# A change to a kernel

A Trainium2 kernel in raw Bass. Each change is traced through the code before it is run; then its result is given, and at the end why.

## The inputs

From the reference program:

~~~python
kernel_name = 'mk_hybrid_d2_jaxref_r8_9a4760'
~~~

The reference program's inputs, by name, type and shape:

~~~text
L0_attn_a_x: float32 [2, 512, 512]
L0_attn_a_Wq_d: float32 [512, 12]
L0_attn_a_bq_d: float32 [12]
L0_attn_a_W_qk: float32 [12, 128]
L0_attn_a_b_qk: float32 [128]
L0_attn_a_Wkv_d: float32 [512, 4]
L0_attn_a_bkv_d: float32 [4]
L0_attn_a_Wv_u: float32 [4, 512]
L0_attn_a_bv_u: float32 [512]
L0_attn_a_Wo: float32 [512, 512]
L0_attn_a_bo: float32 [512]
L0_attn_b_Wq: float32 [4096, 512]
L0_attn_b_Wkr: float32 [512, 512]
L0_attn_b_Wdk: float32 [512, 512]
L0_attn_b_Wupk: float32 [512, 512]
L0_attn_b_Wupv: float32 [1024, 512]
L0_attn_b_Wo: float32 [512, 4096]
L0_ffn_weight: float32 [512, 512]
L0_ffn_bias: float32 [512]
L0_ffn_lora_A: float32 [3, 16, 512]
L0_ffn_lora_B: float32 [3, 512, 16]
L0_ffn_lora_start_indices: int32 [4]
L1_attn_a_wq_a: float32 [192, 512]
L1_attn_a_q_norm_w: float32 [192]
L1_attn_a_wq_b: float32 [6144, 192]
L1_attn_a_wkv_a: float32 [128, 512]
L1_attn_a_kv_norm_w: float32 [64]
L1_attn_a_wkv_b: float32 [8192, 64]
L1_attn_a_wo: float32 [512, 4096]
L1_attn_b_qkv_w: float32 [512, 1536]
L1_attn_b_qkv_b: float32 [1536]
L1_attn_b_out_w: float32 [512, 512]
L1_attn_b_out_b: float32 [512]
L1_ffn_W_base: float32 [512, 512]
L1_ffn_b_base: float32 [512]
L1_ffn_W_router: float32 [8, 512]
L1_ffn_A: float32 [8, 16, 512]
L1_ffn_B: float32 [8, 512, 16]
~~~

## The kernel

This version passes the check below. Parts that the changes do not touch are left out, as marked.

~~~python
from contextlib import ExitStack
import numpy as np
import concourse.bass as bass
from concourse import mybir
F32 = mybir.dt.float32
F32R = mybir.dt.float32r
BF16 = mybir.dt.bfloat16
I32 = mybir.dt.int32
U16 = mybir.dt.uint16
U32 = mybir.dt.uint32
ALU = mybir.AluOpType
ACT = mybir.ActivationFunctionType
AX = mybir.AxisListType
P = 128
BATCH, SEQ, DIM = 2, 512, 512
TILES = BATCH * SEQ // P
QT = SEQ // P
KT = DIM // P
HEADS = 32
LN_EPS = 1e-5
def mm3(pe, out, lhs, rhs, start, stop):
    pe.matmul(out, lhs[0], rhs[0], start=start, stop=False)
    pe.matmul(out, lhs[1], rhs[0], start=False, stop=False)
    return pe.matmul(out, lhs[0], rhs[1], start=False, stop=stop)
def pair(hi, lo, *idx):
    return hi[idx], lo[idx]
class Names:
# ... lines 28 to 30 left out
    def sb(self, name, shape, dt=F32):
        return self.ctx.enter_context(self.nc.sbuf_tensor(f"{self.prefix}_{name}", shape, dt))
    def early(self, name, shape, dt=F32):
        with self.nc.sbuf_tensor(f"{self.prefix}_{name}", shape, dt) as buffer:
            return buffer
    def ps(self, name, shape, dt=F32):
        return self.ctx.enter_context(self.nc.psum_tensor(f"{self.prefix}_{name}", shape, dt))
    def sem(self, name):
        self.sems.append(self.nc.alloc_semaphore(f"{self.prefix}_{name}"))
        return self.sems[-1]
# ... lines 41 to 43 left out
class Norm:
    def __init__(self, n, name, banks, turned=None, xn=None):
# ... lines 46 to 50 left out
        self.turned = [n.ps(f"{name}_turned{i}", [P, KT, P]) for i in range(banks)] if turned is None else turned
        self.s_stats, self.s_aggr, self.s_std, self.s_rstd, self.s_offset = [
            n.sem(f"{name}_{k}") for k in ("stats", "aggr", "std", "rstd", "offset")]
        self.s_xn, self.s_turned, self.s_hi, self.s_lo = [
            n.sem(f"{name}_{k}") for k in ("xn", "turned", "hi", "lo")]
# ... lines 56 to 62 left out
    def factors(self, dve, t):
        dve.wait_ge(self.s_std, t + 1)
        dve.reciprocal(self.rstd[:, t:t + 1], self.std[:, t:t + 1]).then_inc(self.s_rstd, 1)
        dve.wait_ge(self.s_rstd, t + 1)
        dve.scalar_tensor_tensor(self.offset[:, t:t + 1], self.meanvar[:, t, 0:1], -1.0, self.rstd[:, t:t + 1],
                                 ALU.mult, ALU.mult).then_inc(self.s_offset, 1)
# ... lines 69 to 74 left out
    def turn(self, pe, m, t):
        banks = len(self.turned)
        pe.wait_ge(self.s_xn, t + 1)
        if t >= banks:
            pe.wait_ge(self.s_lo, t - banks + 1)
# ... lines 80 to 82 left out
    def hi(self, act, t, into):
        act.wait_ge(self.s_turned, t + 1)
        act.activation(into, self.turned[t % len(self.turned)][:, :, :], ACT.Copy).then_inc(self.s_hi, 1)
    def lo(self, dve, t, into, hi):
        dve.wait_ge(self.s_hi, t + 1)
        dve.tensor_tensor(into, self.turned[t % len(self.turned)][:, :, :], hi.bitcast(F32),
                          ALU.subtract).then_inc(self.s_lo, 1)
def ffn0_chain(nc, m, d, prefix, project=None):
    ADAPTERS, RANK = 3, 16
    filled = list(m.pre_count)
    AR = ADAPTERS * RANK
    with ExitStack() as ctx:
        n = Names(nc, ctx, prefix)
        bias, ones = n.sb("bias", [1, DIM]), n.sb("ones", [2, P])
# ... lines 97 to 115 stand in the diff
            w_of = lambda pre: pre[:, :].rearrange("p (k o) -> p k o", k=KT)
            w_hi = [w_of(m.pre_r[0]), n.sb("w_hi1", [P, KT, DIM], F32R)]
# ... lines 118 to 121 left out
        first, second = Norm(n, "first", banks), Norm(n, "second", banks)
        y = [n.ps(f"y{i}", [P, DIM]) for i in range(2)]
        s_load, s_ones, s_bias, s_blo, s_parts, s_y, s_x = [
# ... lines 125 to 127 left out
        def delta_bank(c):
            return (delta, y[0], y[1])[c][:, :] if c < 3 else delta[:, :]
        @block.sync
        def _(sp):
            sp.dma_start(bias[:, :], d["ffn0_bias"].unsqueeze(0)).then_inc(s_load, 16)
            if project:
# ... lines 134 to 142 stand in the diff
                sp.wait_ge(s_y, QT)
                m.prefetch(sp, 0, m.pre[0][:, 0:KT * 320].rearrange("p (k o) -> p k o", k=KT),
                           d["b1_down"].rearrange("(k p) o -> p k o", p=P))
        @block.gpsimd
        def _(pool):
            pool.memset(ones[:, :], 1.0).then_inc(s_ones, 1)
# ... lines 149 to 159 left out
        def tile_of(turned, t):
            return turned[:, t % 2, :, :]
# ... lines 162 to 164 left out
        def _(act):
            def bias_hi():
                act.wait_ge(s_ones, 1)
# ... lines 168 to 180 stand in the diff
                b, k = divmod(c, KT)
                act.wait_ge(s_merged, c + 1)
                act.activation(w_hi[b][:, k, :], merged[:, c % 2, :], ACT.Copy).then_inc(s_whi, 1)
            def first_hi(t):
                if t >= 2:
# ... lines 186 to 196 stand in the diff
                bias_hi()
                for i in range(TILES + 3):
                    if i >= 3:
                        second.hi(act, i - 3, final(m.xnT_hi, i - 3))
# ... lines 201 to 232 left out
        @block.vector
        def _(dve):
# ... lines 235 to 246 stand in the diff
                if c >= 2:
                    dve.wait_ge(s_wlo, c - 1)
                dve.tensor_tensor(merged[:, c % 2, :], fw[:, c % KT, :], delta_bank(c), ALU.add).then_inc(s_merged, 1)
            def merged_lo(c):
                b, k = divmod(c, KT)
                dve.wait_ge(s_whi, c + 1)
                dve.tensor_tensor(w_lo[b][:, k, :], merged[:, c % 2, :], w_hi[b][:, k, :].bitcast(F32),
                                  ALU.subtract).then_inc(s_wlo, 1)
            def add_first(t):
                dve.wait_ge(s_py, t + 1)
                dve.tensor_tensor(m.x[:, t, :], m.x[:, t, :], p_y[t % 2][:, :], ALU.add).then_inc(s_px, 1)
                dve.wait_ge(s_px, t + 1)
                first.statistics(dve, m, t)
            def add(t):
                dve.wait_ge(s_y, t + 1)
                dve.tensor_tensor(m.x[:, t, :], m.x[:, t, :], y[t % 2][:, :], ALU.add).then_inc(s_x, 1)
                dve.wait_ge(s_x, t + 1)
# ... lines 264 to 273 stand in the diff
                    if 2 <= i <= KT + 1:
                        merged_lo(KT + i - 2)
                    if i >= 3:
                        second.lo(dve, i - 3, final(m.xnT_lo, i - 3), final(m.xnT_hi, i - 3))
                    if 1 <= i <= TILES:
                        first.lo(dve, i - 1, tile_of(xT_lo, i - 1), tile_of(xT_hi, i - 1))
# ... lines 280 to 296 left out
            else:
# ... lines 298 to 303 left out
                for i in range(-1, TILES + 2):
# ... lines 305 to 310 left out
                    if i >= 2:
                        second.lo(dve, i - 2, final(m.xnT_lo, i - 2), final(m.xnT_hi, i - 2))
# ... lines 313 to 316 left out
        @block.tensor
        def _(pe):
# ... lines 319 to 345 stand in the diff
                if c >= 3:
                    pe.wait_ge(s_merged, 1 if c == 3 else c)
                pe.matmul(delta_bank(c), gated_a[:, b, bass.ts(k, P)], lora_b[:, :], start=True, stop=True).then_inc(
                    s_delta, 1)
            def linear(t):
# ... lines 351 to 361 left out
                pe.wait_ge(first.s_hi, t + 1)
# ... lines 363 to 366 left out
                pe.wait_ge(first.s_lo, t + 1)
                for k in range(KT):
                    pe.matmul(y[t % 2][:, :], xT_lo[:, t % 2, k, :], w_hi[b][:, k, :], start=False, stop=False)
                if t == 0:
                    pe.wait_ge(s_ones, 2)
# ... lines 372 to 402 left out
def ffn1_chain(nc, m, d, prefix, project=False):
# ... lines 404 to 406 left out
    HALF = TILES // 2
    AHEAD = 1 if project else 2
    filled = list(m.pre_count)
    with ExitStack() as ctx:
# ... lines 411 to 428 left out
        if project:
            pw = by_k(m.pre[0][:, :])
            pw_hi, pw_lo = n.sb("pw_hi", [P, KT, DIM], F32R), n.sb("pw_lo", [P, KT, DIM], F32R)
            tokT_hi, tokT_lo = n.sb("tokT_hi", [P, 2, KT, P], F32R), n.sb("tokT_lo", [P, 2, KT, P], F32R)
            p_turned, p_y = n.ps("p_turned", [P, KT, P]), n.ps("p_y", [P, DIM])
            s_pwhi, s_pwlo, s_pturned, s_phi, s_plo, s_py, s_px, s_w, s_stored = [
                n.sem(k) for k in ("p_whi", "p_wlo", "p_turned", "p_hi", "p_lo", "p_y", "p_x", "w", "stored")]
        first = Norm(n, "first", 1)
# ... lines 437 to 439 left out
        turned = n.ps("turned", [P, HALF, P])
        y = [n.ps(f"y{i}", [P, DIM]) for i in range(3)]
        s_whi, s_wlo, s_wahi, s_walo, s_wbhi, s_wblo = [n.sem(k) for k in ("whi", "wlo", "wahi", "walo", "wbhi", "wblo")]
# ... lines 443 to 472 left out
        def _(act):
            def first_weights_hi(k):
                act.activation(pw_hi[:, k, :], pw[:, k, :], ACT.Copy).then_inc(s_pwhi, 1)
# ... lines 476 to 538 left out
        def _(dve):
            def first_weights_lo(k):
                dve.wait_ge(s_pwhi, k + 1)
                dve.tensor_tensor(pw_lo[:, k, :], pw[:, k, :], pw_hi[:, k, :].bitcast(F32), ALU.subtract).then_inc(s_pwlo, 1)
# ... lines 543 to 626 left out
            def add(t):
# ... lines 628 to 813 left out
class Units:
# ... lines 815 to 821 left out
        self.turned = [n.ps(f"probsT_ps{i}", [P, QT, P]) for i in range(2)]
# ... lines 823 to 825 left out
            self.recip = n.sb("recip", [P, BATCH, QT, together])
# ... lines 827 to 835 left out
        self.s_scores, self.s_max, self.s_exp, self.s_recip, self.s_turned = [
            n.sem(k) for k in ("scores", "max", "exp", "recip", "turned")]
        self.s_scaled = [n.sem("scaled_even"), n.sem("scaled_odd")]
        self.s_copied = [n.sem("copied_even"), n.sem("copied_odd")]
        self.s_pv, self.s_fill, self.s_hi, self.s_lo = [n.sem(k) for k in ("pv", "fill", "outhi", "outlo")]
# ... lines 841 to 864 left out
    def turn(self, pe, m, i, u, qt):
# ... lines 866 to 907 left out
    def scale(self, eng, i, u, qt):
        eng.wait_ge(self.s_recip, done(i * self.per_turn + u))
        p = self.probs[:, u % 4, 0:self.keys(qt) * P]
        recip = self.recip[:, u % 4:u % 4 + 1]
# ... lines 912 to 923 left out
    def wait_slot(self, eng, i, u, fill):
        turn, h = divmod(u // self.per_batch - 2, self.batches)
        eng.wait_ge(self.s_fill, done(i * self.fills + fill["O", h] + turn * self.fills))
    def lo(self, dve, i, fill, into_lo, into_hi, full):
# ... lines 928 to 948 left out
    def hi(self, act, i, fill, into_hi, full):
        act.wait_ge(self.s_fill, done(i * self.fills + fill))
        act.activation(into_hi, full, ACT.Copy).then_inc(self.s_hi, 1)
class TwoPassUnits(Units):
    def __init__(self, n, fills, together, vdim, probsT_odd):
        self.fills, self.together, self.vdim, self.causal = fills, together, vdim, False
        self.by_query = [n.ps(f"by_query{i}", [P, SEQ]) for i in range(2)]
        self.by_key = [n.ps(f"by_key{i}", [P, SEQ]) for i in range(2)]
# ... lines 957 to 959 left out
        self.recip = n.sb("recip", [P, BATCH, QT, together])
# ... lines 961 to 963 left out
        self.s_scores, self.s_max, self.s_maxT, self.s_shifted, self.s_by_key, self.s_exp = [
            n.sem(k) for k in ("scores", "max", "maxT", "shifted", "by_key", "exp")]
        self.s_fill, self.s_lo, self.s_recip = [n.sem(k) for k in ("fill", "outlo", "recip")]
# ... lines 967 to 997 left out
    def shift(self, dve, i, b, queries):
        dve.wait_ge(self.s_maxT, done(i * BATCH + b))
        dve.tensor_tensor(self.shifted[:, b, :, :].rearrange("p t q -> p (t q)"),
                          self.maxT[:, :, :].rearrange("p t q -> p (t q)"), queries.bitcast(F32),
                          ALU.add).then_inc(self.s_shifted, 1)
    def exponential(self, act, i, b, u, fill):
        act.wait_ge(self.s_by_key, done(self.of(i, b, u)))
        act.wait_ge(self.s_fill, done(i * self.fills + fill - self.fills))
        act.activation(self.probsT[b][:, u // self.together, u % self.together, :, :].rearrange("p t q -> p (t q)"),
# ... lines 1007 to 1013 stand in the diff
    STEPS = TURNS * BATCH
    N = BATCH * SEQ
    NG, NU = 8, QT * G
# ... lines 1017 to 1019 left out
    for step in range(STEPS + 1):
# ... lines 1021 to 1028 left out
    with ExitStack() as ctx:
        n = Names(nc, ctx, prefix)
        down = m.pre[1][:, 0:KT * 2 * P].rearrange("p (k o) -> p k o", k=KT)
        down_hi = m.pre_r[1][:, KT * 2 * P:2 * KT * 2 * P].rearrange("p (k o) -> p k o", k=KT)
        down_lo = n.sb("down_lo", [P, KT, 2 * P], F32R)
# ... lines 1034 to 1041 stand in the diff
        lat_hi, lat_lo = n.sb("lat_hi", [P, N], F32R), n.sb("lat_lo", [P, N], F32R)
        key_part = n.sb("key_part", [P, N], F32R)
        keys = n.sb("keys", [P, N], F32R)
# ... lines 1045 to 1051 stand in the diff
        probsT = [n.sb("probsT", [P, QT, G, QT, P]), m.probsT_odd]
        zeros, s_zeros = n.sb("zeros", [P, P], BF16), n.sem("zeros")
        by_query = [n.ps(f"by_query{i}", [P, 2, SEQ]) for i in range(2)]
        by_key = [n.ps(f"by_key{i}", [P, SEQ]) for i in range(2)]
        aux, out = n.ps("aux", [P, QT, P]), n.ps("out", [P, QT, P])
# ... lines 1057 to 1063 left out
        s_x = [n.sem(f"x{t}") for t in range(TILES)]
        s_starts, s_gate, s_ident, s_const, s_eps = [n.sem(k) for k in ("starts", "gate", "ident", "const", "eps")]
# ... lines 1066 to 1076 stand in the diff
            def load_x(t):
                b, at = divmod(t, QT)
# ... lines 1079 to 1082 left out
            sp.dma_start(m.ident[:, :], d["ident"]).then_inc(s_ident, 16)
            load_x(1)
# ... lines 1085 to 1117 stand in the diff
        def _(act):
            act.wait_ge(s_eps, 1)
            for t in range(TILES + 1):
# ... lines 1121 to 1123 left out
                if t >= 1:
                    norm.hi(act, t - 1, m.xnT_hi[:, :, bass.ts(t - 1, P)])
                if t == 3:
                    act.wait_ge(s_load, 16 * LOADS)
# ... lines 1128 to 1135 stand in the diff
                               bias=down_bias[:, g % 2:g % 2 + 1]).then_inc(s_latev, 1)
            def split_latents(b):
                act.wait_ge(s_latev, 2 * (b + 1))
# ... lines 1139 to 1148 stand in the diff
                    act.wait_ge(s_q, step - 1)
                act.activation(query_part[:, step % 2, :], aux_flat, ACT.Copy, scale=row_kind[:, 2:3])\
                    .then_inc(s_qpart, 1)
            def exponential(step, u):
                kt, j = divmod(u, G)
# ... lines 1154 to 1158 left out
            def output(step):
# ... lines 1160 to 1162 left out
                act.activation(o_sb[:, step % 2, :, :], out[:, :, :], ACT.Copy).then_inc(s_osb, 1)
# ... lines 1164 to 1167 left out
            signed_queries(0)
            latents(3)
# ... lines 1170 to 1177 stand in the diff
                    if g >= 1 and 1 <= step <= STEPS:
                        exponential(step - 1, 2 * g - 2)
# ... lines 1180 to 1185 left out
        def _(dve):
# ... lines 1187 to 1202 left out
            def low_weights(at, lo, full, hi):
                dve.wait_ge(s_hi, at)
                dve.tensor_tensor(lo, full, hi.bitcast(F32), ALU.subtract).then_inc(s_lo, 1)
# ... lines 1206 to 1209 left out
            for t in range(TILES + 1):
# ... lines 1211 to 1214 left out
                if t >= 1:
                    norm.lo(dve, t - 1, m.xnT_lo[:, :, bass.ts(t - 1, P)], m.xnT_hi[:, :, bass.ts(t - 1, P)])
                if t == 4:
# ... lines 1218 to 1233 stand in the diff
            low_latents(0)
            mix_keys(0)
            def mix_queries(step):
                dve.wait_ge(s_qpart, step + 1)
                dve.scalar_tensor_tensor(queries[:, step % 2, :], aux_flat, row_kind[:, 3:4],
                                         query_part[:, step % 2, :].bitcast(F32), ALU.mult,
                                         ALU.add).then_inc(s_q, 1)
            def maximum(step, g):
                qt, a = divmod(g, 2)
                dve.wait_ge(s_by_query, NG * step + g + 1)
# ... lines 1244 to 1247 left out
            def shift(step):
# ... lines 1249 to 1251 left out
                dve.tensor_tensor(shifted[:, step % 2, :], aux_flat, queries[:, step % 2, :].bitcast(F32),
                                  ALU.add).then_inc(s_shifted, 1)
            def to_tokens(step):
# ... lines 1255 to 1267 stand in the diff
                        maximum(step, g)
                    if step == 0 and g == 0:
# ... lines 1270 to 1278 left out
        def _(pe):
            def latents(g, parts=range(KT)):
                pe.wait_ge(norm.s_lo, QT * (g // 2 + 1))
                if g >= 2:
                    pe.wait_ge(s_latev, g - 1)
                for k in parts:
                    last = mm3(pe, proj[g % 2], pair(down_hi, down_lo, slice(None), k, bass.ts(g % 2, P)),
                               pair(m.xnT_hi, m.xnT_lo, slice(None), k, bass.ts(g // 2, SEQ)),
# ... lines 1287 to 1298 stand in the diff
                    kind, step = fills[at]
# ... lines 1300 to 1306 stand in the diff
            def turn_maxima(step):
                pe.wait_ge(s_max, NG * (step + 1))
                aux_free(("M", step))
                for qt in range(QT):
                    last = pe.transpose(aux[:, qt, :], negmax[:, step % 2, qt, :], m.ident[:, :])
                last.then_inc(s_aux, 1)
            def scores(step, g):
                qt, a = divmod(g, 2)
                b = step % BATCH
                if NG * step + g >= 2:
                    pe.wait_ge(s_max, NG * step + g - 1)
                if g == 0:
                    pe.wait_ge(s_q, step + 1)
                    pe.wait_ge(s_kmix, 1 + min(step, 1))
                if step == 0 and g < 2:
                    pe.wait_ge(s_latev, 3 + g)
# ... lines 1323 to 1327 left out
            def scores_by_key(step, u):
                kt, j = divmod(u, G)
                b = step % BATCH
                if NU * step + u >= 2:
                    pe.wait_ge(s_exp, NU * step + u - 1)
# ... lines 1333 to 1345 stand in the diff
                              stop=first is not None)
            def times_v(step, kt):
                turn, b = divmod(step, BATCH)
                pe.wait_ge(s_exp, NU * step + G * (kt + 1))
# ... lines 1350 to 1357 stand in the diff
            def back_to_tokens(step):
                pe.wait_ge(s_osb, step + 1)
                aux_free(("T", step))
                for qt in range(QT):
                    last = pe.transpose(aux[:, qt, :], o_sb[:, step % 2, qt, :], m.ident[:, :])
                last.then_inc(s_aux, 1)
            pe.wait_ge(s_ident, 16)
            for t in range(TILES):
                norm.turn(pe, m, t)
                if t == 5:
                    pe.wait_ge(s_lo, 1)
# ... lines 1369 to 1371 left out
            latents(0, range(2, KT))
            latents(1)
# ... lines 1374 to 1380 stand in the diff
            for step in range(STEPS + 2):
                for g in range(NG):
# ... lines 1383 to 1389 left out
                    if after < NG * STEPS:
                        scores(after // NG, after % NG)
# ... lines 1392 to 1395 left out
                    if g in (4, 6) and 1 <= step <= STEPS:
                        times_v(step - 1, (g - 4) // 2)
# ... lines 1398 to 1404 stand in the diff
                        add_zeros()
                    if g == 5 and step >= 2:
                        back_to_tokens(step - 2)
def attn0b_block(nc, m, d, prefix):
    G, TURNS, HD, ROT = 4, 8, 128, 64
    filled = list(m.pre_count)
    PAIRS = 2
# ... lines 1412 to 1427 left out
        at, p = divmod(r, PAIRS)
        i, t = divmod(at, TILES)
        return at, i, t // QT, t % QT, p
    with ExitStack() as ctx:
# ... lines 1432 to 1452 left out
        negmax, sums, recip = [n.sb(k, [P, 2, PAIRS]) for k in ("negmax", "sums", "recip")]
# ... lines 1454 to 1458 left out
        turned = n.ps("turned", [P, PAIRS, QT, P])
# ... lines 1460 to 1464 left out
        s_proj, s_chi, s_clo, s_krot, s_kadd, s_phi, s_plo, s_v = [
# ... lines 1466 to 1470 left out
        s_wq, s_wo, s_wqhi, s_wqlo, s_wohi, s_wolo = [n.sem(k) for k in ("wq", "wo", "wqhi", "wqlo", "wohi", "wolo")]
        s_c, s_e, s_rope, s_qadd, s_qhi, s_qlo, s_x = [n.sem(k) for k in ("c", "e", "rope", "qadd", "qhi", "qlo", "x")]
        s_scores, s_max, s_exp, s_recip, s_scaled, s_turned, s_pv, s_ohi, s_olo = [
# ... lines 1474 to 1963 left out
def attn1a_block(nc, m, d, prefix):
    G, TURNS = 4, HEADS // 4
    QLORA, LAT, ROT, HD = 192, 64, 64, 128
    filled = list(m.pre_count)
    NA = QLORA + LAT + ROT
    RMS_EPS = 1e-6
    PAIRS = 2
    PER = BATCH * PAIRS * QT
    ROUNDS = TURNS * PER
    GROUPS = TURNS * BATCH * PAIRS
# ... lines 1974 to 2003 left out
    with ExitStack() as ctx:
# ... lines 2005 to 2030 left out
        sums, recip = n.sb("sums", [P, 2, QT, PAIRS]), n.sb("recip", [P, 2, QT, PAIRS])
# ... lines 2032 to 2036 left out
        turned, out = n.ps("turned", [P, QT, P]), n.ps("out", [P, QT, P])
# ... lines 2038 to 2049 left out
        s_scores, s_max, s_exp, s_turned, s_pv, s_recip, s_wide, s_row, s_on, s_ohi, s_olo = [
            n.sem(k) for k in ("scores", "max", "exp", "turned", "pv", "recip", "wide", "row", "on", "ohi", "olo")]
# ... lines 2052 to 2355 left out
                dve.tensor_tensor(wo_lo[:, k, :], aux[FILL["G", i, k] % 2][:, :], wo_hi[:, k, :].bitcast(F32),
                                  ALU.subtract).then_inc(s_glo, 1)
# ... lines 2358 to 2391 left out
        def _(pe):
# ... lines 2393 to 2497 left out
            def turn(r, e):
# ... lines 2499 to 2542 left out
def attn1b_block(nc, m, d, prefix):
    G, TURNS, HD = 4, HEADS // 4, 16
    PAIRS, ROWS = 2, 64
# ... lines 2546 to 2550 left out
    GROUPS = [(3, 0), (2, 0), (3, 1), (2, 1), (1, None), (0, None)]
    BY_KEY = [(0, (0,)), (0, (1,)), (0, (2,)), (0, (3,)), (1, (0,)), (1, (1,)), (1, (2,)), (1, (3,)),
              (2, (0, 2)), (2, (1, 3)), (3, (0, 2)), (3, (1, 3))]
    NG, NU = len(GROUPS), len(BY_KEY)
    EXP_OF_KT = [4, 8, 10, 12]
    fills = []
    for step in range(STEPS + 2):
# ... lines 2558 to 2562 left out
    filled = list(m.pre_count)
    blocks = [(kind, mt, b) for kind in range(KINDS) for mt in range(KT) for b in range(BATCH)]
    with ExitStack() as ctx:
# ... lines 2566 to 2574 left out
            turned_sb = take_sb("turned", [P, 2, SEQ])
# ... lines 2576 to 2583 left out
        bias_v, out_bias = n.sb("bias_v", [P, DIM]), n.sb("out_bias", [P, DIM])
        ident408 = n.sb("ident408", [P, P], BF16)
        values = n.sb("values", [P, TILES, HEADS, 2 * HD])
# ... lines 2587 to 2589 left out
        recip = n.sb("recip", [P, 2, QT, G])
        by_query = [n.ps(f"by_query{i}", [P, 2, SEQ]) for i in range(2)]
        by_key = [n.ps(f"by_key{i}", [P, SEQ]) for i in range(2)]
        aux, out = n.ps("aux", [P, QT, P]), n.ps("out", [P, QT, P])
        proj = [by_query[0][:, 0, :], by_query[1][:, 0, :]]
        s_out_bias, s_biased = n.sem("out_bias"), n.sem("biased")
        s_load, s_w, s_whi, s_wlo, s_zero, s_ones = [n.sem(k) for k in ("load", "w", "whi", "wlo", "zero", "ones")]
        s_rope, s_late = n.sem("rope"), n.sem("late")
        s_proj, s_raw, s_swap, s_cos, s_sin, s_turned, s_hi, s_lo, s_v = [
# ... lines 2599 to 2605 left out
        s_pv, s_osb, s_recip, s_out = [n.sem(k) for k in ("pv", "osb", "recip", "tokens")]
# ... lines 2607 to 2704 left out
        def _(act):
# ... lines 2706 to 2727 left out
            def exponential(step, u):
                kt, js = BY_KEY[u]
# ... lines 2730 to 2763 left out
        def _(dve):
# ... lines 2765 to 2771 left out
            def turn(i):
# ... lines 2773 to 2842 left out
        def _(pe):
# ... lines 2844 to 2860 left out
            def project_values(t):
                if t < 2:
                    pe.wait_ge(s_raw, NB - 1 + t)
                else:
                    pe.wait_ge(s_v, t - 1)
                for k in range(KT):
                    if t == 0:
                        pe.wait_ge(s_wlo, KT * 2 + k + 1)
                    last = mm3(pe, proj[t % 2], pair(m.xnT_hi, m.xnT_lo, slice(None), k, bass.ts(t, P)),
                               pair(w_hi, w_lo, slice(None), 0, k), start=k == 0, stop=k == KT - 1)
                last.then_inc(s_proj, 1)
# ... lines 2872 to 2910 left out
            def scores_by_key(step, u):
                kt, js = BY_KEY[u]
# ... lines 2913 to 2924 left out
            def times_v(step, kt):
                turn, b = divmod(step, BATCH)
# ... lines 2927 to 2935 left out
            def back_to_tokens(step):
                pe.wait_ge(s_osb, step + 1)
# ... lines 2938 to 2950 left out
            pe.wait_ge(s_v, TILES)
# ... lines 2952 to 2974 left out
def lay_out_attention(o, a):
# ... lines 2976 to 2979 left out
    both = np.zeros((DIM, P), np.float32)
    both[:, 0:12], both[:, 32:36] = q, kv
    o["a0_down"] = np.concatenate([rows.reshape(DIM, P), both], 1)
    bias = np.zeros((P, 2), np.float32)
    bias.reshape(4, 32, 2)[:, 0:12, 0] = np.tile(a["L0_attn_a_bkv_d"], 3)
    bias.reshape(4, 32, 2)[:, 12, 0] = 1.0
    bias[0:12, 1], bias[12, 1], bias[32:36, 1] = a["L0_attn_a_bq_d"], 1.0, a["L0_attn_a_bkv_d"]
    bias[36, 1] = 1.0
    o["a0_down_bias"] = bias
    wqk = np.concatenate([a["L0_attn_a_W_qk"], a["L0_attn_a_b_qk"][None]], 0).reshape(13, 8, 4, 1, 4)
# ... lines 2990 to 2996 stand in the diff
    o["b0_kv"] = t(np.stack([a["L0_attn_b_Wdk"], halves(a["L0_attn_b_Wkr"]), upv[0], halves(a["L0_attn_b_Wupk"]),
                             upv[1]]), (0, 2, 1))
    o["b0_q"] = t(a["L0_attn_b_Wq"].reshape(8, DIM, DIM), (0, 2, 1))
    o["b0_o"] = t(a["L0_attn_b_Wo"]).reshape(8, DIM, DIM)
    turned = np.concatenate([np.arange(0, 64, 2), np.arange(1, 64, 2)])
    kva = a["L1_attn_a_wkv_a"]
    o["b1_down"] = t(np.concatenate([a["L1_attn_a_wq_a"], kva[0:64], kva[64:128][turned]], 0))
    tail_twice = np.concatenate([np.arange(192), np.arange(128, 192)])
# ... lines 3005 to 3017 left out
class Model:
    def __init__(self, nc, ctx):
        self.x = ctx.enter_context(nc.sbuf_tensor("x_resident", [P, TILES, DIM], F32))
        with nc.sbuf_tensor("xnT", [P, 2, KT, TILES * P], F32R) as xnT:
            self.xnT_hi, self.xnT_lo = xnT[:, 0], xnT[:, 1]
        self.probsT_odd = ctx.enter_context(nc.sbuf_tensor("probsT_odd", [P, QT, 4, QT, P], F32))
        self.ident = ctx.enter_context(nc.sbuf_tensor("ident_f32", [P, P], F32))
# ... lines 3025 to 3028 left out
        self.pre, self.pre_r = [], []
        for i in range(2):
            with nc.sbuf_tensor(f"pre_r{i}", [P, KT * DIM], F32R) as rounded:
                self.pre_r.append(rounded)
            self.pre.append(ctx.enter_context(nc.sbuf_tensor(f"pre{i}", [P, KT * DIM], F32)))
# ... lines 3034 to 3036 left out
        self.s_pre = [n.sem(f"pre{i}") for i in range(2)]
        self.s_merged = [n.sem(f"merged_{k}") for k in ("hi", "lo")]
        self.pre_count = [0, 0]
    def prefetch(self, eng, i, into, of):
        eng.dma_start(into, of).then_inc(self.s_pre[i], 16)
        self.pre_count[i] += 16
    def wait_pre(self, eng, i, filled):
        eng.wait_ge(self.s_pre[i], filled[i])
# ... lines 3045 to 3051 stand in the diff
        ffn0_chain(nc, m, d, "ffn0_after_b")
        attn1a_block(nc, m, d, "attn1a")
        ffn1_chain(nc, m, d, "ffn1_after_a")
        with nc.sbuf_tensor("attn1b_tok", [P, TILES, DIM], F32) as m.tok:
            attn1b_block(nc, m, d, "attn1b")
            ffn1_chain(nc, m, d, "ffn1_after_b", project=True)
def shape_constants():
    bf16 = lambda x: (x.astype(np.float32).view(np.uint32) >> 16).astype(np.uint16)
# ... lines 3060 to 3077 left out
    first = lambda x: x[:, 0:32]
# ... lines 3079 to 3083 left out
    both, signed = np.concatenate([cos, cos], 1), np.concatenate([-sin, sin], 1)
# ... lines 3085 to 3126 left out
~~~

## The check

Each version is built for the chip and then run in the instruction-level simulator with its race detector on. The run must end, and the outputs must be finite and agree with the reference within bounds. A version can fail by a data race, a semaphore race, a deadlock, NaN or inf, wrong values, a read of memory that it has not written, or a refusal by the build. The simulator fills memory that was never written with NaN and refuses most reads of bytes that still belong to an earlier tile.

## Change 1, to the kernel above

~~~diff
--- before.py
+++ after.py
@@ -97,19 +97,16 @@
         bias_parts, bias_lo, ones_r = n.sb("bias_parts", [2, DIM], F32R), n.sb("bias_lo", [1, DIM], F32R), n.sb(
             "ones_r", [2, P], F32R)
         if project:
-            pw = m.pre[0][:, :].rearrange("p (k o) -> p k o", k=KT)
             fw = m.pre[1][:, :].rearrange("p (k o) -> p k o", k=KT)
-            pw_hi, pw_lo = n.sb("pw_hi", [P, KT, DIM], F32R), n.sb("pw_lo", [P, KT, DIM], F32R)
-            tokT_hi, tokT_lo = n.sb("tokT_hi", [P, 2, KT, P], F32R), n.sb("tokT_lo", [P, 2, KT, P], F32R)
+            tokT_hi, tokT_lo = n.sb("tokT_hi", [P, 2, P], F32R), n.sb("tokT_lo", [P, 2, P], F32R)
             lora_a, lora_b = n.sb("lora_a", [AR, DIM]), n.sb("lora_b", [AR, DIM])
             gated_a = n.sb("gated_a", [AR, BATCH, DIM])
             merged = n.sb("merged", [P, 2, DIM])
             w_hi = [n.sb(f"w_hi{b}", [P, KT, DIM], F32R) for b in range(BATCH)]
             w_lo = [n.sb(f"w_lo{b}", [P, KT, DIM], F32R) for b in range(BATCH)]
-            p_turned, delta = n.ps("p_turned", [P, KT, P]), n.ps("delta", [P, DIM])
+            p_turned, delta = n.ps("p_turned", [P, P]), n.ps("delta", [P, DIM])
             p_y = [n.ps(f"p_y{i}", [P, DIM]) for i in range(2)]
-            s_pwhi, s_pwlo, s_pturned, s_phi, s_plo, s_py, s_px = [
-                n.sem(f"p_{k}") for k in ("whi", "wlo", "turned", "hi", "lo", "y", "x")]
+            s_pturned, s_phi, s_plo, s_py, s_px = [n.sem(f"p_{k}") for k in ("turned", "hi", "lo", "y", "x")]
             s_lora, s_gated, s_delta, s_merged, s_whi, s_wlo, s_stored = [
                 n.sem(k) for k in ("lora", "gated", "delta", "merged", "whi", "wlo", "stored")]
         else:
@@ -134,9 +131,6 @@
                 sp.dma_start(lora_a[:, :], d["lora_a"]).then_inc(s_lora, 16)
                 sp.dma_start(lora_b[:, :], d["lora_b"]).then_inc(s_lora, 16)
             if project:
-                sp.wait_ge(s_pwhi, KT)
-                sp.wait_ge(s_pwlo, KT)
-                m.prefetch(sp, 0, pw, d["b0_kv"][0].rearrange("(k p) o -> p k o", p=P))
                 sp.wait_ge(s_merged, 2 * KT)
                 m.prefetch(sp, 1, fw, d["b0_kv"][1].rearrange("(k p) o -> p k o", p=P))
             else:
@@ -168,13 +162,11 @@
                 act.activation(ones_r[:, :], ones[:, :], ACT.Copy).then_inc(s_ones, 1)
                 act.wait_ge(s_load, 16)
                 act.activation(bias_parts[0:1, :], bias[:, :], ACT.Copy).then_inc(s_bias, 1)
-            def first_weights_hi(k):
-                act.activation(pw_hi[:, k, :], pw[:, k, :], ACT.Copy).then_inc(s_pwhi, 1)
             def tokens_hi(t):
                 act.wait_ge(s_pturned, t + 1)
                 if t >= 2:
                     act.wait_ge(s_py, t - 1)
-                act.activation(tile_of(tokT_hi, t), p_turned[:, :, :], ACT.Copy).then_inc(s_phi, 1)
+                act.activation(tokT_hi[:, t % 2, :], p_turned[:, :], ACT.Copy).then_inc(s_phi, 1)
             def gate(b):
                 act.activation(gated_a[:, b, :], lora_a[:, :], ACT.Copy, scale=m.gate[:, b:b + 1]).then_inc(s_gated, 1)
             def merged_hi(c):
@@ -186,11 +178,7 @@
                     act.wait_ge(s_y, t - 1)
                 first.hi(act, t, tile_of(xT_hi, t))
             if project:
-                m.wait_pre(act, 0, filled)
-                first_weights_hi(0)
                 tokens_hi(0)
-                for k in range(1, KT):
-                    first_weights_hi(k)
                 act.wait_ge(s_lora, 32)
                 for b in range(BATCH):
                     gate(b)
@@ -235,12 +223,9 @@
             def rest_of_bias():
                 dve.wait_ge(s_bias, 1)
                 dve.tensor_tensor(bias_lo[:, :], bias[:, :], bias_parts[0:1, :].bitcast(F32), ALU.subtract).then_inc(s_blo, 1)
-            def first_weights_lo(k):
-                dve.wait_ge(s_pwhi, k + 1)
-                dve.tensor_tensor(pw_lo[:, k, :], pw[:, k, :], pw_hi[:, k, :].bitcast(F32), ALU.subtract).then_inc(s_pwlo, 1)
             def tokens_lo(t):
                 dve.wait_ge(s_phi, t + 1)
-                dve.tensor_tensor(tile_of(tokT_lo, t), p_turned[:, :, :], tile_of(tokT_hi, t).bitcast(F32),
+                dve.tensor_tensor(tokT_lo[:, t % 2, :], p_turned[:, :], tokT_hi[:, t % 2, :].bitcast(F32),
                                   ALU.subtract).then_inc(s_plo, 1)
             def merge(c):
                 dve.wait_ge(s_delta, c + 1)
@@ -264,10 +249,7 @@
                 second.statistics(dve, m, t)
             if project:
                 m.wait_pre(dve, 1, filled)
-                first_weights_lo(0)
                 tokens_lo(0)
-                for k in range(1, KT):
-                    first_weights_lo(k)
                 for i in range(TILES + 3):
                     if 2 <= i <= TILES + 1:
                         add(i - 2)
@@ -319,27 +301,16 @@
             def turn_tokens(t):
                 if t >= 1:
                     pe.wait_ge(s_plo, t)
-                for k in range(KT):
-                    last = pe.transpose(p_turned[:, k, :], m.tok[:, t, bass.ts(k, P)], m.ident[:, :])
-                last.then_inc(s_pturned, 1)
+                pe.transpose(p_turned[:, :], m.tok[:, t, :], m.ident[:, :]).then_inc(s_pturned, 1)
             def project_hi(t):
                 pe.wait_ge(s_phi, t + 1)
                 if t >= 2:
                     pe.wait_ge(s_px, t - 1)
-                for k in range(KT):
-                    if t == 0:
-                        pe.wait_ge(s_pwhi, k + 1)
-                    pe.matmul(p_y[t % 2][:, :], tokT_hi[:, t % 2, k, :], pw_hi[:, k, :], start=k == 0, stop=False)
+                pe.matmul(p_y[t % 2][:, :], tokT_hi[:, t % 2, :], m.po_hi[:, :], start=True, stop=False)
             def project_rest(t):
-                for k in range(KT):
-                    if t == 0:
-                        pe.wait_ge(s_pwlo, k + 1)
-                    pe.matmul(p_y[t % 2][:, :], tokT_hi[:, t % 2, k, :], pw_lo[:, k, :], start=False, stop=False)
+                pe.matmul(p_y[t % 2][:, :], tokT_hi[:, t % 2, :], m.po_lo[:, :], start=False, stop=False)
                 pe.wait_ge(s_plo, t + 1)
-                for k in range(KT):
-                    last = pe.matmul(p_y[t % 2][:, :], tokT_lo[:, t % 2, k, :], pw_hi[:, k, :], start=False,
-                                     stop=k == KT - 1)
-                last.then_inc(s_py, 1)
+                pe.matmul(p_y[t % 2][:, :], tokT_lo[:, t % 2, :], m.po_hi[:, :], start=False, stop=True).then_inc(s_py, 1)
             def adapters(c):
                 b, k = divmod(c, KT)
                 pe.wait_ge(s_gated, b + 1)
@@ -1007,7 +978,8 @@
                        self.by_key[u % 2][:, :], ACT.Exp).then_inc(self.s_exp, 1)
 def attn0a_block(nc, m, d, prefix):
     QLAT, KVLAT, HD = 12, 4, 16
-    VROWS = slice(32, 32 + KVLAT + 1)
+    VROWS = slice(32, 64)
+    VW = 32
     ROWS = 3 * KVLAT
     MAX_ROW, GROUP = ROWS, 32
     G, TURNS = 4, HEADS // 4
@@ -1034,8 +1006,10 @@
         down_bias = n.sb("down_bias", [P, 2])
         wqk = n.sb("wqk", [QLAT + 1, TURNS * P])
         wqk_hi, wqk_lo = n.sb("wqk_hi", [QLAT + 1, TURNS * P], F32R), n.sb("wqk_lo", [QLAT + 1, TURNS * P], F32R)
-        wv = n.sb("wv", [P, DIM])
-        wv_hi, wv_lo = n.sb("wv_hi", [P, DIM], F32R), n.sb("wv_lo", [P, DIM], F32R)
+        wv = n.sb("wv", [P, KT, VW])
+        bv = n.sb("bv", [P, KT, P])
+        wo = n.sb("wo", [P, KT, DIM])
+        merged, bias_v = n.sb("merged", [P, DIM]), n.sb("bias_v", [P, DIM])
         out_bias = n.sb("out_bias", [P, DIM])
         row_kind = n.sb("row_kind", [P, 4])
         lat = m.pre[0][:, :].rearrange("p (g t) -> p g t", g=2)
@@ -1045,7 +1019,7 @@
         query_part = n.sb("query_part", [P, 2, SEQ], F32R)
         queries = n.sb("queries", [P, 2, SEQ], F32R)
         shifted = n.sb("shifted", [P, 2, SEQ], F32R)
-        values = n.sb("values", [P, TILES, HEADS, 2 * HD])
+        values = n.sb("values", [P, TILES, VW])
         negmax = n.sb("negmax", [P, 2, QT, P])
         recip = n.sb("recip", [P, 2, QT, G])
         o_sb = n.sb("o_sb", [P, 2, QT, P])
@@ -1066,11 +1040,12 @@
         s_out_bias, s_biased = n.sem("out_bias"), n.sem("biased")
         s_load, s_ones, s_hi, s_lo, s_lat, s_latev, s_kmix, s_vps, s_v = [
             n.sem(k) for k in ("load", "ones", "hi", "lo", "lat", "latev", "kmix", "vps", "vready")]
+        s_wo, s_merged, s_merged_copy, s_both = [n.sem(k) for k in ("wo", "merged", "merged_copy", "both_biases")]
         s_aux, s_qpart, s_q, s_shifted = [n.sem(k) for k in ("aux", "qpart", "q", "shifted")]
         s_by_query, s_max, s_by_key, s_exp = [n.sem(k) for k in ("by_query", "max", "by_key", "exp")]
         s_pv, s_osb, s_recip, s_out = [n.sem(k) for k in ("pv", "osb", "recip", "tokens")]
         block = ctx.enter_context(nc.Block(no_gpsimd_drain=True))
-        LOADS = 5
+        LOADS = 4
         aux_flat = aux[:, :, :].rearrange("p t q -> p (t q)")
         @block.sync
         def _(sp):
@@ -1085,33 +1060,37 @@
             load_x(2)
             sp.dma_start(down[:, :, :], d["a0_down"].rearrange("(k p) o -> p k o", p=P)).then_inc(s_load, 16)
             load_x(3)
-            for dst, name in ((down_bias[:, :], "a0_down_bias"), (wqk[:, :], "a0_wqk"), (wv[VROWS, :], "a0_wv"),
-                              (row_kind[:, :], "a0_row_kind")):
+            for dst, name in ((down_bias[:, :], "a0_down_bias"), (wqk[:, :], "a0_wqk"), (row_kind[:, :], "a0_row_kind")):
                 sp.dma_start(dst, d[name]).then_inc(s_load, 16)
             for t in range(4, TILES):
                 load_x(t)
             sp.dma_start(m.ident16[:, :].bitcast(U16), d["ident16"]).then_inc(s_const, 16)
             sp.dma_start(m.mask[:, :, :].bitcast(U16), d["mask"]).then_inc(s_const, 16)
+            sp.dma_start(wo[:, :, :], d["a0_wo"].rearrange("(k p) o -> p k o", p=P)).then_inc(s_wo, 16)
+            sp.dma_start(wv[:, :, :], d["a0_wv"].rearrange("(k p) c -> p k c", p=P)).then_inc(s_wo, 16)
+            sp.dma_start(bv[:, :, :], d["a0_bv"].rearrange("(k p) c -> p k c", p=P)).then_inc(s_wo, 16)
             sp.dma_start(out_bias[:, :], d["a0_bo"].partition_broadcast(P)).then_inc(s_out_bias, 16)
-            sp.wait_ge(s_lo, 5)
+            sp.wait_ge(s_lo, 4)
             sp.wait_ge(s_lat, 4)
             m.prefetch(sp, 1, m.pre[1][:, :].rearrange("p (k o) -> p k o", k=KT),
                        d["ffn0_w"].rearrange("(k p) o -> p k o", p=P))
-            sp.wait_ge(s_hi, 7)
+            sp.wait_ge(s_hi, 6)
             sp.wait_ge(s_kmix, 2)
+            sp.wait_ge(s_vps, 2)
             m.prefetch(sp, 0, m.pre[0][:, :].rearrange("p (k o) -> p k o", k=KT),
-                       d["a0_wo"].rearrange("(k p) o -> p k o", p=P))
+                       d["b0_kv"][0].rearrange("(k p) o -> p k o", p=P))
         @block.gpsimd
         def _(pool):
             pool.memset(m.eps[:, :], LN_EPS).then_inc(s_eps, 1)
             pool.memset(zeros[:, :], 0.0).then_inc(s_zeros, 1)
             pool.memset(negmax[:, :, :, :], 0.0).then_inc(s_ones, 1)
-            pool.memset(values[:, :, :, HD:2 * HD], 0.0).then_inc(s_ones, 1)
-            pool.wait_ge(s_ones, 2)
-            pool.memset(values[:, :, :, HD:HD + 1], 1.0).then_inc(s_ones, 1)
+            pool.wait_ge(s_merged_copy, 2)
+            pool.tensor_tensor(m.po_lo[:, :], merged[:, :], m.po_hi[:, :].bitcast(F32), ALU.subtract)
             pool.wait_ge(s_out_bias, 16)
+            pool.wait_ge(s_merged_copy, 3)
+            pool.tensor_tensor(out_bias[:, :], out_bias[:, :], bias_v[:, :], ALU.add).then_inc(s_both, 1)
             pool.wait_ge(norm.s_xn, TILES)
-            pool.wait_ge(s_kmix, 2)
+            pool.wait_ge(s_both, 1)
             for t in range(TILES):
                 pool.tensor_tensor(m.x[:, t, :], m.x[:, t, :], out_bias[:, :], ALU.add).then_inc(s_biased, 1)
         @block.scalar
@@ -1128,8 +1107,6 @@
                     act.activation(down_hi[:, :, :], down[:, :, :], ACT.Copy).then_inc(s_hi, 1)
                 if t == 4:
                     act.activation(wqk_hi[:, :], wqk[:, :], ACT.Copy).then_inc(s_hi, 1)
-                if t == 5:
-                    act.activation(wv_hi[VROWS, :], wv[VROWS, :], ACT.Copy).then_inc(s_hi, 1)
             def latents(g):
                 act.wait_ge(s_lat, g + 1)
                 act.activation(lat[:, g % 2, bass.ts(g // 2, SEQ)], proj[g % 2], ACT.Identity,
@@ -1139,10 +1116,16 @@
                 act.activation(lat_hi[:, bass.ts(b, SEQ)], lat[:, 1, bass.ts(b, SEQ)], ACT.Copy).then_inc(s_hi, 1)
                 act.activation(key_part[:, bass.ts(b, SEQ)], lat[:, 0, bass.ts(b, SEQ)], ACT.Copy,
                                scale=row_kind[:, 0:1]).then_inc(s_hi, 1)
-            def copy_values(t):
-                act.wait_ge(s_vps, t + 1)
-                act.activation(values[:, t, :, 0:HD], by_key[t % 2][:, :].rearrange("p (h x) -> p h x", x=HD),
+            def copy_values(b):
+                act.wait_ge(s_vps, b + 1)
+                act.activation(values[:, b * QT:(b + 1) * QT, :], out[:, b, :].rearrange("p (t c) -> p t c", c=VW),
                                ACT.Copy).then_inc(s_v, 1)
+            def copy_merged():
+                act.wait_ge(s_merged, 1)
+                act.activation(merged[:, :], by_key[0][:, :], ACT.Copy).then_inc(s_merged_copy, 1)
+                act.activation(m.po_hi[:, :], by_key[0][:, :], ACT.Copy).then_inc(s_merged_copy, 1)
+                act.wait_ge(s_merged, 2)
+                act.activation(bias_v[:, :], by_key[1][:, :], ACT.Copy).then_inc(s_merged_copy, 1)
             def signed_queries(step):
                 act.wait_ge(s_aux, FILL["Q", step])
                 if step >= 2:
@@ -1170,8 +1153,11 @@
             split_latents(1)
             for step in range(STEPS + 2):
                 for g in range(NG):
-                    if step == 0:
-                        copy_values(g)
+                    if step == 0 and g == 1:
+                        copy_values(0)
+                        copy_values(1)
+                    if step == 0 and g == NG - 1:
+                        copy_merged()
                     if g == 0 and step >= 2:
                         exponential(step - 2, NU - 2)
                         exponential(step - 2, NU - 1)
@@ -1218,16 +1204,14 @@
                     low_weights(1, down_lo[:, :, :], down[:, :, :], down_hi[:, :, :])
                 if t == 5:
                     low_weights(2, wqk_lo[:, :], wqk[:, :], wqk_hi[:, :])
-                if t == 6:
-                    low_weights(3, wv_lo[VROWS, :], wv[VROWS, :], wv_hi[VROWS, :])
             def low_latents(b):
                 half = bass.ts(b, SEQ)
-                dve.wait_ge(s_hi, 4 + 2 * b)
+                dve.wait_ge(s_hi, 3 + 2 * b)
                 dve.tensor_tensor(lat_lo[:, half], lat[:, 1, half], lat_hi[:, half].bitcast(F32),
                                   ALU.subtract).then_inc(s_lo, 1)
             def mix_keys(b):
                 half = bass.ts(b, SEQ)
-                dve.wait_ge(s_hi, 5 + 2 * b)
+                dve.wait_ge(s_hi, 4 + 2 * b)
                 dve.scalar_tensor_tensor(keys[:, half], lat[:, 0, half], row_kind[:, 1:2],
                                          key_part[:, half].bitcast(F32), ALU.mult, ALU.add).then_inc(s_kmix, 1)
             choose_adapters()
@@ -1255,13 +1239,13 @@
                 turn, b = divmod(step, BATCH)
                 dve.wait_ge(s_aux, FILL["T", step])
                 x = aux[:, :, :].rearrange("p t (g x) -> p t g x", g=G)
-                dve.reciprocal(recip[:, step % 2, :, :], x[:, :, :, HD]).then_inc(s_recip, 1)
+                dve.reciprocal(recip[:, step % 2, :, :], x[:, :, :, KVLAT]).then_inc(s_recip, 1)
                 dve.wait_ge(s_recip, step + 1)
-                dve.tensor_tensor(m.tok[:, b * QT:(b + 1) * QT, bass.ts(turn, G * HD)].rearrange(
-                    "p t (g x) -> p t g x", g=G), x[:, :, :, 0:HD],
-                    recip[:, step % 2, :, :].unsqueeze(3).broadcast_to([P, QT, G, HD]), ALU.mult).then_inc(s_out, 1)
+                dve.tensor_tensor(m.tok[:, b * QT:(b + 1) * QT, bass.ts(turn, G * KVLAT)].rearrange(
+                    "p t (g x) -> p t g x", g=G), x[:, :, :, 0:KVLAT],
+                    recip[:, step % 2, :, :].unsqueeze(3).broadcast_to([P, QT, G, KVLAT]), ALU.mult).then_inc(s_out, 1)
             mix_queries(0)
-            dve.wait_ge(s_ones, 3)
+            dve.wait_ge(s_ones, 1)
             for step in range(STEPS + 2):
                 for g in range(NG):
                     if step < STEPS:
@@ -1287,12 +1271,22 @@
                                start=k == 0, stop=k == KT - 1)
                     if k == KT - 1:
                         last.then_inc(s_lat, 1)
-            def project_values(t):
-                pe.wait_ge(s_lo, 4 + t // QT)
-                if t >= 2:
-                    pe.wait_ge(s_v, t - 1)
-                mm3(pe, by_key[t % 2][:, :], pair(lat_hi, lat_lo, VROWS, bass.ts(t, P)),
-                    pair(wv_hi, wv_lo, VROWS), start=True, stop=True).then_inc(s_vps, 1)
+            def turn_values(b):
+                pe.wait_ge(s_latev, 2 * (b + 1))
+                for at in range(QT):
+                    last = pe.transpose(out[:, b, bass.ts(at, VW)], lat[VROWS, 1, bass.ts(b * QT + at, P)],
+                                        m.ident[VROWS, VROWS])
+                last.then_inc(s_vps, 1)
+            def merge(k):
+                if k == 0:
+                    pe.wait_ge(s_wo, 48)
+                last = pe.matmul(by_key[0][bass.ts(k, VW), :], wv[:, k, :], wo[:, k, :], start=True, stop=True)
+                if k == KT - 1:
+                    last.then_inc(s_merged, 1)
+            def merge_bias(k):
+                last = pe.matmul(by_key[1][:, :], bv[:, k, :], wo[:, k, :], start=k == 0, stop=k == KT - 1)
+                if k == KT - 1:
+                    last.then_inc(s_merged, 1)
             def aux_free(fill):
                 at = FILL[fill] - 2
                 if at >= 0:
@@ -1300,7 +1294,7 @@
                     pe.wait_ge({"Q": s_q, "M": s_shifted, "T": s_out}[kind], step + 1)
             def project_queries(step):
                 turn, b = divmod(step, BATCH)
-                pe.wait_ge(s_lo, 4 + min(step, 1))
+                pe.wait_ge(s_lo, 3 + min(step, 1))
                 aux_free(("Q", step))
                 mm3(pe, aux_flat, pair(wqk_hi, wqk_lo, slice(None), bass.ts(turn, P)),
                     pair(lat_hi, lat_lo, slice(0, QLAT + 1), bass.ts(b, SEQ)), start=True, stop=True).then_inc(s_aux, 1)
@@ -1333,13 +1327,16 @@
                 if u == 0:
                     pe.wait_ge(s_shifted, step + 1)
                 if step == 0 and u == 0:
-                    pe.wait_ge(s_v, TILES)
+                    pe.wait_ge(s_merged_copy, 3)
                 rows = slice(GROUP * j, GROUP * (j + 1))
                 pe.matmul(by_key[u % 2][:, :], keys[rows, bass.ts(b * QT + kt, P)], shifted[rows, step % 2, :],
                           start=True, stop=True).then_inc(s_by_key, 1)
             def add_zeros(first=None):
-                if first is not None and first >= 1:
-                    pe.wait_ge(s_osb, first)
+                if first is not None:
+                    if first >= 1:
+                        pe.wait_ge(s_osb, first)
+                    else:
+                        pe.wait_ge(s_v, BATCH)
                 for _ in range(3):
                     pe.matmul(out[:, 0:2, :].rearrange("v t q -> v (t q)"), zeros[:, :],
                               m.mask[:, :, :].rearrange("p e x -> p (e x)"), start=first is not None,
@@ -1350,8 +1347,8 @@
                 if kt == 0 and step >= 1:
                     pe.wait_ge(s_osb, step)
                 for j in range(G):
-                    last = pe.matmul(out[2 * HD * j:2 * HD * (j + 1), :, :].rearrange("v t q -> v (t q)"),
-                                     values[:, b * QT + kt, G * turn + j, :],
+                    last = pe.matmul(out[VW * j:VW * (j + 1), :, :].rearrange("v t q -> v (t q)"),
+                                     values[:, b * QT + kt, :],
                                      probsT[step % 2][:, kt, j, :, :].rearrange("p t q -> p (t q)"),
                                      start=kt == 0, stop=kt == QT - 1)
                 last.then_inc(s_pv, 1)
@@ -1374,7 +1371,7 @@
             latents(2)
             project_queries(0)
             latents(3)
-            pe.wait_ge(s_ones, 3)
+            pe.wait_ge(s_ones, 1)
             pe.wait_ge(s_zeros, 1)
             pe.wait_ge(s_const, 32)
             scores(0, 0)
@@ -1398,7 +1395,13 @@
                     if g == 1 and step + 1 < STEPS:
                         project_queries(step + 1)
                     if step == 0:
-                        project_values(g)
+                        if g < BATCH:
+                            turn_values(g)
+                        elif g < 4:
+                            merge(2 * g - 4)
+                            merge(2 * g - 3)
+                        else:
+                            merge_bias(g - 4)
                     if g == 3 and 1 <= step <= STEPS:
                         add_zeros(first=step - 1)
                     if g in (5, 7) and 1 <= step <= STEPS or g == 1 and step >= 2:
@@ -2990,7 +2993,11 @@
     spread = np.zeros((13, 8, 4, 8, 4), np.float32)
     spread[:, :, :, 0:3, :] = wqk
     o["a0_wqk"] = spread.reshape(13, 8 * P)
-    o["a0_wv"] = np.concatenate([a["L0_attn_a_Wv_u"], a["L0_attn_a_bv_u"][None]], 0)
+    wv = np.zeros((4, 8, 16, 8, 4), np.float32)
+    for h in range(8):
+        wv[:, h, :, h, :] = t(a["L0_attn_a_Wv_u"].reshape(4, 4, 8, 16)[:, :, h], (1, 2, 0))
+    o["a0_wv"] = wv.reshape(DIM, 32)
+    o["a0_bv"] = np.repeat(a["L0_attn_a_bv_u"][:, None], P, 1)
     o["a0_wo"], o["a0_bo"] = a["L0_attn_a_Wo"], a["L0_attn_a_bo"]
     halves = lambda w: t(w.reshape(4, 2, 2, 32, DIM), (0, 2, 1, 3, 4)).reshape(DIM, DIM)
     upv = a["L0_attn_b_Wupv"].reshape(2, DIM, DIM)
@@ -3045,7 +3052,9 @@
 def build(nc, d):
     with ExitStack() as ctx:
         m = Model(nc, ctx)
-        with nc.sbuf_tensor("attn0a_tok", [P, TILES, DIM], F32) as m.tok:
+        with nc.sbuf_tensor("attn0a_tok", [P, TILES, P], F32) as m.tok, \
+                nc.sbuf_tensor("attn0a_out_hi", [P, DIM], F32R) as m.po_hi, \
+                nc.sbuf_tensor("attn0a_out_lo", [P, DIM], F32R) as m.po_lo:
             attn0a_block(nc, m, d, "attn0a")
             ffn0_chain(nc, m, d, "ffn0_after_a", project=True)
         attn0b_block(nc, m, d, "attn0b")
~~~

### Trace

1. Hunks in order.
- ffn0 buffers: `pw`, `pw_hi`, `pw_lo`, `s_pwhi`, `s_pwlo` go; `tokT_*` become [P,2,P]; `p_turned` becomes [P,P].
- ffn0 SP: the `pre[0]` prefetch of `b0_kv[0]` and two waits go.
- ffn0 ACT/DVE: `first_weights_*` and `m.wait_pre(act, 0, filled)` go.
- ffn0 PE: one transpose, three matmuls against `m.po_hi`/`m.po_lo`.
- attn0a: `VROWS` 32:64, `VW` 32; new `wv`, `bv`, `wo`, `merged`, `bias_v`; `values` [P,8,32]; new `s_wo`, `s_merged`, `s_merged_copy`, `s_both`; `LOADS` 4.
- SP: three loads on `s_wo`; waits lowered; `b0_kv[0]` now prefetched here after `s_vps` 2.
- Pool: `values` memsets go; writes `po_lo`, adds `bias_v`; the `s_kmix` wait goes.
- ACT: `copy_values(b)`, `copy_merged`.
- DVE: `s_hi` counts; `to_tokens` uses `KVLAT`.
- PE: `turn_values`, `merge`, `merge_bias`; waits in `scores_by_key`, `add_zeros`; `times_v`.
- Host: `a0_wv`, `a0_bv`; `m.tok` [P,8,128]; `po_hi`, `po_lo`.

2. Counts. `s_load`: `down`, bias, `wqk`, `row_kind` = 4 loads, 64 = `16 * LOADS`. `s_hi`: `down_hi` 1, `wqk_hi` 2, `lat_hi` 3, `key_part` 4, then 5, 6. `low_latents` waits 3, 5; `mix_keys` 4, 6; SP 6. `s_lo`: 1, 2, then `lat_lo` 3, 4; `project_queries` waits 3 then 4, SP 4. `s_ones` reaches only 1, and both waiters ask 1. `s_wo` is waited at the full 48. Every number fits.

3. `turn_values(b)`. It reads `lat[32:64, 1, ...]`, written by ACT `latents(2b+1)`, increment number 2b+2: `pe.wait_ge(s_latev, 2 * (b + 1))` matches. All 128 rows are written; `both[:, 32:36]` gives kv in rows 32–35, `bias[36, 1] = 1.0` gives ones in row 36, rows 37–63 are zero. Input and `m.ident[VROWS, VROWS]` both start at partition 32, as the Trainium skill, TensorE: Matmul & The Clock Gate, demands for the row position. Output is [128,32] fp32 into `out[:, b, 32at:32at+32]`. `lat` is plain F32, so no rounded type is involved. Can the `pre[0]` prefetch overwrite `lat` early? The new `sp.wait_ge(s_vps, 2)` covers these reads; the DVE reads stay under `s_kmix` 2, with `low_latents` printed before `mix_keys`.

4. The `out` bank is 4×128×4 = 2048 bytes, one bank. PE writes it at step 0, g=0 and g=1. Could ACT read half 0 while PE writes half 1? On ACT at g=1, `copy_values(0)` waits `s_vps` ≥ 1, which fires after `turn_values(0)`. So either ACT needs another wait that implies `turn_values(1)` finished, or PE needs one that implies ACT's read finished. ACT's earlier instructions are `signed_queries(0)`, `latents(3)` and `split_latents(1)`; where step 1's `signed_queries` call sits is left out. On PE, `project_queries(1)` at g=1 stands before `turn_values(1)`, so `s_aux` cannot imply it. No printed wait before `copy_values(0)` covers `turn_values(1)`.

5. Following that. The Trainium skill, PSUM — Partial Sum Buffer, says two engines on one bank and quadrant collide even at disjoint columns. ACT reads `out[:, 0, :]` on 128 partitions, bytes 0–511; PE writes `out[:, 1, :]`, bytes 512–1023, the same bank, all quadrants. PE's `turn_values(1)` waits only `s_latev` 4, from ACT's `latents(3)`, issued before the loop. Does PE's g=1 depend on ACT passing `copy_values(0)`? `scores` waits on DVE `s_max`; `project_queries(1)` waits `s_lo` 4 and `s_q` 1, which come from ACT's `split_latents(1)` and `signed_queries(0)`, both before the loop. No printed line orders the ACT read against the PE write in either direction. The author's move of both copies to g=1 may point to a wait in ACT's left-out lines 1180–1185; lines 1398–1404 show nothing from PE after `turn_values(1)` at g=1 except `add_zeros`, whose condition `g == 1 and step >= 2` is false at step 0.

6. Correction of scope to step 5. The position at g=1 only delays issue on ACT. ACT's g=0 work at step 0 in the printed lines is empty: both `exponential` branches need step ≥ 1. Any `signed_queries(1)` there waits `s_aux` for Q1, which precedes `turn_values(1)`, and would push ACT's read to begin just as PE starts those transposes. The pair stays unordered by printed lines; the bytes are disjoint, the bank is shared.

7. Later use of `out`. `add_zeros(first=0)` at step 1, g=3, waits `s_v` 2. `times_v(0, 0)` comes at g=4, after it on PE. The plain `add_zeros()` calls need step ≥ 1 and g ≥ 5. Closed by `pe.wait_ge(s_v, BATCH)`, which also gives `values` to `times_v`.

8. `merge`. g=2: k=0,1; g=3: k=2,3. Output `by_key[0][32k:32k+32, :]`, starts 0/32/64/96, each its own quadrant with `start=True`; lhsT [128,32], rhs [128,512], fp32. `times_v` already writes the same four positions. `merge_bias` k=0..3 at g=4..7 accumulates in `by_key[1]`, another tensor. ACT reads `by_key[0]` after `s_merged` 1, `by_key[1]` after 2. PE reuses both after `s_merged_copy` 3; the ScalarE queue is strict FIFO and the three increments come from one engine. ACT reaches `copy_merged` at g=7 without depending on `scores_by_key`, so no cycle forms.

9. Values. `wv[q,h,d,h,c] = Wv_u[c, (8q+h)*16+d]`, row index 128q+16h+d, column 4h+c. `merge(k)` gives row 32k+4h+c = head (8k+h)·4+c. `m.tok` column: 16·turn+4g+c = head·4+c. They agree. The sum sits at column 4 = `KVLAT`, from row 36. `bias_v` = bv·Wo on every partition, valid since probabilities sum to one.

10. Pool. `po_lo` waits `s_merged_copy` 2 (`merged`, `po_hi`) and is written as F32R from SBUF inputs; the Trainium skill does not say whether GpSimd may write that type. It has no increment; its reader is in the next block, and the block has `no_gpsimd_drain=True`. Later Pool instructions raise `s_both` and `s_biased`; no printed line waits on `s_biased`. The add to `out_bias` waits the DMA and count 3; `s_both` orders the adds to `m.x`. The removed `s_kmix` wait is implied: PE merges follow `scores`, though only `s_kmix` 1 there; `norm.s_xn` still guards the reads of `m.x`.

11. ffn0 removals. `m.wait_pre(act, 0, filled)` guarded only `pw`. `b0_kv[0]` now lands earlier; `pre_count[0]` is one prefetch lower and attn0b takes `filled` from it. Whether ffn0 with `project` touches `pre[0]` otherwise: no printed line does. `s_plo`, `s_py`, `s_px` waits keep their numbers. Space shrinks: `values` 32 KiB to 1, `tok` 16 to 4, against about 17 KiB added.

12. Weighing. Counts, layouts and legality close on the printed lines. The open fault is steps 4–6: ACT's `copy_values(0)` on the `out` bank against PE's `turn_values(1)`, guarded by `s_vps` ≥ 1 only. It is met early, at step 0, g=1, and a bank conflict counts as a data race. Below it rank the unsignalled `po_lo` write and the F32R output on Pool, both resting on unseen lines. A pass remains possible if a left-out ACT wait orders the pair. The forecast is a data race on the `out` bank.

Verdict before the run: it fails with a data race (chance of passing: 36 in 100).

### Result

The version failed with a data race.

~~~text
PsumBankConflict: PSUM bank conflict (core 0): PE WRITE(attn0a_out) and the earlier Activation READ(attn0a_out) both use PSUM bank 7, partitions 0-31, and nothing orders them: the earlier instruction is Activation instruction #36 and engine PE is only synchronized with Activation instructions through #34.
Prior Instruction I-177 : ACT Activation wait:S[attn0a_vps]>=1 out=[dt.float32@attn0a_values_set:[[256, 128], [1, 128]]] in=[dt.float32@attn0a_out_set:[[512, 128], [1, 128]], 0, 1, 0] func=ActivationFunctionType.Copy  update:S[attn0a_vready]++1
Current Instruction I-1464 :  PE Matmult wait:S[attn0a_latev]>=4 out=[dt.float32@attn0a_out_set+128:[[512, 128], [1, 32]]] in=[dt.float32@ident_f32_set+4128:[[128, 32], [1, 32]], dt.float32@pre0_set+67072:[[2048, 32], [1, 128]]] start_tensor_calc=True stop_tensor_calc=True is_transpose=True tile_size=(32, 128) tile_position=(32, 0) 
~~~

## Trying a fix

Steps 4 to 6 found this fault. Activation #36, I-177, is `copy_values(0)` with `attn0a_vps` >= 1; I-1464 is the PE transpose of `turn_values(1)` with `attn0a_latev` >= 4, at `out+128` in bank 7. The copy has to wait for both turns.

~~~diff
--- before.py
+++ after.py
@@ -1118,5 +1118,5 @@
                                scale=row_kind[:, 0:1]).then_inc(s_hi, 1)
             def copy_values(b):
-                act.wait_ge(s_vps, b + 1)
+                act.wait_ge(s_vps, BATCH)
                 act.activation(values[:, b * QT:(b + 1) * QT, :], out[:, b, :].rearrange("p (t c) -> p t c", c=VW),
                                ACT.Copy).then_inc(s_v, 1)
~~~

With count 2, both groups of transposes end before either copy reads the bank, and `add_zeros(first=0)` already waits for both copies. No printed PE wait up to `turn_values(1)` needs an increment that follows the copies, so no cycle should form. Hidden risks are the unsignalled `po_lo` write on Pool, its F32R output, and the 512-byte `p_turned` ahead of whole-bank tensors. The two on Pool rest on unseen lines, and a pass is likelier than not. Chance of passing: 75 in 100.

The patched version passed the check.

The run confirms that the raised count ends the conflict, with no cycle and no second fault; the patched version was not run on a chip. The patch cures the fault. It gives up the overlap of `copy_values(0)` with `turn_values(1)`. The try's "The copy has to wait for both turns" is too strict. A PE wait for `s_v` of 1 before `turn_values(1)` would order the pair the other way (not run). The forecast's risks on Pool rested on left-out lines; the check reports no fault there or for `p_turned`.

## Why change 1 failed

The rule is in the Trainium skill, PSUM — Partial Sum Buffer: two engines that access one bank and quadrant at the same time collide even at disjoint columns. Before the change the copies read `by_key[t % 2]`, separate banks, and `pe.wait_ge(s_v, t - 1)` guarded their reuse. On a real device the two accesses can overlap, and that page then gives status 1004 and mostly wrong data for the reader (not run).

The trace in hindsight. Steps 4 to 6 decided it and named the exact pair; they rested on left-out ACT lines, and the message settles that no unseen wait orders it.

Step 7's "need step ≥ 1 and g ≥ 5" is false: the printed condition also admits `g == 1 and step >= 2`. Those calls still come after the `s_v` wait on PE. Step 10's "only `s_kmix` 1 there" is doubtful. `merge_bias(3)` at step 0, g=7, stands after `scores(after // NG, after % NG)`, and `scores(0, 0)` precedes the loop. If `after` runs one ahead (its line is left out), that call is `scores(1, 0)`, which waits `s_kmix` 2, and the removed wait is implied through `s_merged_copy` 3 and `s_both`. Step 11's "about 17 KiB added" is low: the new buffers sum to 18.5 KiB per partition.

Step 10 also left open whether anything waits on `s_biased`, and step 11 rested on unseen uses of `pre[0]`. The patched version keeps the `po_lo` write on Pool: the build accepts its F32R output and the simulator reports no race, which settles nothing about the chip.

To carry over. When a change packs several results into slices of one PSUM tile of a single bank, check that every two accesses to one bank and quadrant by different engines are ordered, even where their slices differ. Either order will do: the read of one slice may wait for the PE write of another, or that write may wait for the read.
